# A change to a kernel

A Trainium2 kernel in raw Bass. Each change is traced through the code before it is run; then its result is given, and at the end why.

## The inputs

From the reference program:

~~~python
kernel_name = 'mk_cond_seq_d2_seqx_r4_63f1ce'
~~~

The reference program's inputs, by name, type and shape:

~~~text
x: float32 [64, 64, 256]
cond_256: float32 [64, 64]
L0_cond_attn_gamma_w: float32 [256, 64]
L0_cond_attn_beta_w: float32 [256, 64]
L0_cond_W_q: float32 [256, 256]
L0_cond_W_k: float32 [256, 256]
L0_cond_W_v: float32 [256, 256]
L0_cond_W_o: float32 [256, 256]
L0_cond_attn_alpha_w: float32 [256, 64]
L0_cond_ffn_gamma_w: float32 [256, 64]
L0_cond_ffn_beta_w: float32 [256, 64]
L0_cond_gate_w: float32 [1024, 256]
L0_cond_hidden_w: float32 [1024, 256]
L0_cond_out_w: float32 [256, 1024]
L0_cond_out_b: float32 [256]
L0_cond_ffn_alpha_w: float32 [256, 64]
L1_cond_weight: float32 [256]
L1_cond_bias: float32 [256]
L1_cond_lin_w: float32 [256, 64]
L1_cond_lin_b: float32 [256]
~~~

## The kernel

This version passes the check below. Parts that the changes do not touch are left out, as marked.

~~~python
from contextlib import ExitStack
import numpy as np
import concourse.bass as bass
from concourse import mybir
F32, F32R, BF16, I32 = mybir.dt.float32, mybir.dt.float32r, mybir.dt.bfloat16, mybir.dt.int32
ALU, ACT, AX = mybir.AluOpType, mybir.ActivationFunctionType, mybir.AxisListType
P = 128
B, L, D = 64, 64, 256
HEADS, DH = 16, 16
DT = 64
HID = 4 * D
KD = D // P
SEQ = 8
TOK = SEQ * L
GROUPS = B // SEQ
TT = TOK // P
G = 2
J = 4
CH = HID // P
SCALE = (HEADS / D) ** 0.5
EPS_RMS, EPS_LN = 1e-6, 1e-5
NEWTON = 3
# ... lines 23 to 29 stand in the diff
ZEROED = 1
HALF = TOK // 2
FIRST_DEN, FIRST_O, FIRST_PROJ = (7, 4), (6, 5), 0
FIRST_ORDER = tuple((h, part) for part in range(2) for h in range(2))
CUT_ON_DVE = (5,)
# ... lines 35 to 43 left out
C_END = C_SEL + G * SEQ * 2
# ... lines 45 to 56 left out
def build(nc, x, xT, condT, tabT, linT, linb, lnw, lnb, wqkT, wvT, woT, ghT, outT, outb_dram,
          consts, out):
    with ExitStack() as ctx:
        def sb(name, shape, dt=F32):
            return ctx.enter_context(nc.sbuf_tensor(name, shape, dt))
        def sem(name):
            return ctx.enter_context(nc.semaphore(name))
        cst = sb("cst", [P, C_END])
        sel = sb("sel", [P, G * SEQ, P], BF16)
        identb = sb("identb", [P, 64], BF16)
        wqk = sb("wqk", [P, 2, KD, 2 * D], F32R)
# ... lines 68 to 85 left out
        pt = sb("pt", [P, SEQ, J, L])
        x2n = sb("x2n", [P, TT, D])
        work_c = sb("work_c", [P, 2, TOK])
        x2g = sb("x2g", [P, KD, TOK])
        os_ = sb("os", [P, 2, G, TOK], F32R)
        x2 = sb("x2", [P, TT, D])
# ... lines 92 to 97 left out
        row_af = sb("row_af", [P, TT, D])
# ... lines 99 to 106 left out
        banks = ctx.enter_context(nc.psum_tensor("banks", [P, 8, 512], F32))
        rows_dram = nc.dram_tensor("rows_dram", [B, 4, D], F32, kind="Internal").ap()
        rs_dram = nc.dram_tensor("rs_dram", [GROUPS, TOK], F32, kind="Internal").ap()
        ident = cst[:, C_ID:C_ID + P]
        setup_area = pt[0:DT].rearrange("p b j q -> p (b j q)")
# ... lines 112 to 118 left out
        v_kept, v_swapped = (a[:, :, :].rearrange("p k n -> p (k n)") for a in (xn, work_c))
        max_t = banks[:, 6, :].bitcast(BF16)[:, 0:L]
        ld_tables, ld_lin, ld_x, ld_xt, ld_rs, ld_res, ld_aa, ld_af, ld_b, ld_shift = map(
            sem, ("ld_tables", "ld_lin", "ld_x", "ld_xt", "ld_rs", "ld_res", "ld_aa", "ld_af", "ld_b", "ld_shift"))
        ld_stage = [sem("ld_stage%d" % n) for n in range(9)]
        out_stored, rows_stored, rs_stored = map(sem, ("out_stored", "rows_stored", "rs_stored"))
        zeroed, selectors_ready = sem("zeroed"), sem("selectors_ready")
        tables_mm, rows_mm, tables_ready, identb_ready, setup_dve, setup_act, setup_pool = map(
            sem, ("tables_mm", "rows_mm", "tables_ready", "identb_ready", "setup_dve", "setup_act", "setup_pool"))
        stage_hi, stage_lo = sem("stage_hi"), sem("stage_lo")
        k_mm, q_mm, v_mm, s_mm, mt_mm, st_mm, den_mm, o_mm, xt_mm, op_mm, x2t_mm, gate_mm, hidden_mm, out_mm = map(
            sem, ("k_mm", "q_mm", "v_mm", "s_mm", "mt_mm", "st_mm", "den_mm", "o_mm", "xt_mm", "op_mm", "x2t_mm",
                  "gate_mm", "hidden_mm", "out_mm"))
        x0_steps, x0_hi, x0_lo = map(sem, ("x0_steps", "x0_hi", "x0_lo"))
        qpair_ready, ld_linw = sem("qpair_ready"), sem("ld_linw")
        k_ready, q_ready, v_out, v_moved, v_ready, max_ready, negmax_ready, p_ready = map(
            sem, ("k_ready", "q_ready", "v_out", "v_moved", "v_ready", "max_ready", "negmax_ready", "p_ready"))
        nt1_set, x_stats, norm1_steps, xs_scaled, xn_gamma, xn_scaled, xn_beta, xs_hi, xs_lo = map(
            sem, ("nt1_set", "x_stats", "norm1_steps", "xs_scaled", "xn_gamma", "xn_scaled", "xn_beta", "xs_hi", "xs_lo"))
        o_steps, o_hi, o_lo, x2_steps, x2_stats, norm2_steps, x2n_scaled = map(
            sem, ("o_steps", "o_hi", "o_lo", "x2_steps", "x2_stats", "norm2_steps", "x2n_scaled"))
        x2_gamma, x2_beta, x2s_hi, x2s_lo = map(sem, ("x2_gamma", "x2_beta", "x2s_hi", "x2s_lo"))
        first_beta = sem("first_beta")
        tanh_ready, h_steps, h_hi, h_lo = map(sem, ("tanh_ready", "h_steps", "h_hi", "h_lo"))
        x2_kept, x3_steps, ln_stats, ln_mean, ln_scaled, final_steps = map(
# ... lines 144 to 150 stand in the diff
        W = KD * TOK
        stage = (flat(x2n), flat(x2g)[:, 0:W // 2], flat(x2g)[:, W // 2:W], flat(x2), flat(act_t), flat(x2c),
                 flat(row_af), flat(row_b), flat(x2c))
        def ktiles(a):
            return a.rearrange("(k p) n -> p k n", p=P)
        chunks = [(ktiles(w), parts[:, 0], parts[:, 1]) for w, parts in ((wqkT, wqk), (wvT, wv), (woT, wo))]
        EARLY = len(chunks)
        for k in range(KD):
            for h in range(2):
                cols = slice(HID * h, HID * h + HID)
                chunks.append((ktiles(ghT)[:, k, cols], gh[:, 0, k, cols], gh[:, 1, k, cols]))
        for h in range(2):
            cs = slice(CH // 2 * h, CH // 2 * h + CH // 2)
            chunks.append((ktiles(outT)[:, cs], wout[:, 0, cs], wout[:, 1, cs]))
        def stage_view(n):
            shape = chunks[n][1].shape
            return stage[n] if len(shape) == 2 else stage[n].rearrange("p (a n) -> p a n", a=shape[1])
        def later(g):
            return not isinstance(g, int) or g > 0
        def is_last(g):
            return isinstance(g, int) and g == GROUPS - 1
        def rowed(g):
            return not isinstance(g, int) or g > 1
        def half_slot(a, n):
            s = n % 4
            return a[:, s // 2, ..., HALF * (s % 2):HALF * (s % 2) + HALF]
        def half_base(n):
# ... lines 178 to 183 stand in the diff
            return (4, 6, 4, 2)[n] if later(g) else 2 - 2 * (n // 2)
        def quarter(part):
            return slice(HALF * part, HALF * part + HALF)
        def bank_of_proj(g):
            return 6 if later(g) else FIRST_PROJ
        def bank_of_q(g):
            return 4 if later(g) else 0
        def bank_of_v(g):
            if not later(g):
                return 6
            return 2 if rowed(g) else 0
        def bank_of_k(g):
            return 4 if rowed(g) or not later(g) else 2
# ... lines 197 to 211 left out
        passes = [(k, a, b) for a, b in ((0, 0), (1, 0), (0, 1)) for k in range(KD)]
        RS = 1 + 3 * NEWTON
        XS, LS = TT + 1, 2 * TT + 1
        N2 = 1 + RS
        X2, X3, FS = 4, 2, 2
        block = ctx.enter_context(nc.Block())
        @block.sync
        def _(sp):
            def load_stage(n):
                if n == 8:
                    sp.wait_ge(stage_lo, 6)
                sp.dma_start(stage_view(n), chunks[n][0]).then_inc(ld_stage[n], 16)
# ... lines 224 to 239 left out
            def load_rs(g):
                sp.wait_ge(rs_stored, 16 * g - 16)
                sp.dma_start(rs_row[:, :], rs_in[g].to_broadcast([P, TOK])).then_inc(ld_rs, 16)
# ... lines 243 to 246 left out
            def load_rows(dst, r, g, done):
                for b in range(2):
                    sp.dma_start(dst[64 * b:64 * b + 64, :, :],
                                 rows_v[r][g][b:b + 1].to_broadcast([L, TT, D])).then_inc(done, 16)
            def load_aa(g):
                load_rows(row_aa, R_AA, g, ld_aa)
            def load_af(f):
                if later(f):
                    sp.wait_ge(x3_steps, X3 * f)
# ... lines 256 to 260 left out
            def load_shift(f):
                if later(f):
                    sp.wait_ge(final_steps, FS * f + (FS if is_last(f) else 0))
                load_rows(shift, R_SHIFT, f, ld_shift)
            def move_v(g):
                sp.wait_ge(v_out, 2 * g + 1)
                for e in range(2):
                    sp.dma_start(v_swapped[64 * e:64 * e + 64], v_kept[64 - 64 * e:128 - 64 * e])\
# ... lines 269 to 294 left out
            load_stage(8)
            move_v(1)
            def step(i, first=False):
                load_x(i + 1)
# ... lines 299 to 305 stand in the diff
                    load_b(0)
                load_xt(i + 1)
                if first:
                    sp.wait_ge(setup_pool, SETUP_SHIFT)
# ... lines 310 to 342 left out
        def _(pe):
            mm = nc.tensor.matmul
            def warm_up(operand, n, bank=1):
                for _ in range(n):
                    mm(banks[:, bank, :], operand[:, 0:P], operand, start=True, stop=True)
            def setup_tables(names):
                pe.wait_ge(ld_tables, LD_TABLE)
                for i, t in enumerate(names):
# ... lines 351 to 361 left out
            def transpose_x(g):
                pe.wait_ge(xs_scaled, 2 * g + 1)
                if later(g):
                    pe.wait_ge(k_ready, 4)
                steps = [(t, k) for t in range(TT) for k in range(KD)]
                for n, (t, k) in enumerate(steps):
                    if not later(g) and n == len(steps) // 2:
                        pe.wait_ge(xs_scaled, 2)
# ... lines 370 to 379 stand in the diff
                            pe.wait_ge(stage_lo, 1)
                        if b and m == ms[0]:
# ... lines 382 to 388 stand in the diff
                    pe.wait_ge(xs_hi, g + 1)
                else:
                    pe.wait_ge(stage_hi, 1)
                    pe.wait_ge(x0_hi, 1)
                project_qk(g, 1, 4, k_mm)
            def q_proj(g):
                if rowed(g):
                    pe.wait_ge(k_ready, 4 * g + 4)
                elif not later(g):
                    pe.wait_ge(tables_ready, 3)
                project_qk(g, 0, bank_of_q(g), q_mm)
            def v_proj(g):
                base = bank_of_v(g)
                if not later(g):
                    pe.wait_ge(stage_hi, 2)
                    pe.wait_ge(stage_lo, 2)
                elif not isinstance(g, int) or g > 1:
                    pe.wait_ge(h_steps, 2 * CH * (g - 1))
# ... lines 407 to 414 stand in the diff
                        last = mm(banks[:, base + t // 2, D * (t % 2):D * (t % 2) + D],
# ... lines 416 to 422 stand in the diff
                    if n == 0:
                        pe.wait_ge(q_ready, 2)
                    if n == 1:
                        pe.wait_ge(q_ready, 4)
# ... lines 427 to 436 left out
                if n == 0:
                    pe.wait_ge(k_ready, 4 * g + 2)
                h, base = n // 2, bank_of_s(g, n)
                for i in range(4):
                    b = 4 * (n % 2) + i
                    for half in range(2):
                        r = slice(64 * half, 64 * half + 64)
                        last = mm(banks[:, base + half, 2 * L * i:2 * L * i + 2 * L], qpar[r, h, b],
                                  kpair[r, h, :, L * b:L * b + L], start=True, stop=True)
                last.then_inc(s_mm, 1)
            def transpose_max(g):
                if not later(g):
                    pe.wait_ge(v_out, 1)
                for half in range(2):
                    for e in range(2):
                        r = slice(64 * e, 64 * e + 64)
                        rows = slice(64 * half + 32 * e, 64 * half + 32 * e + 32)
                        last = nc.tensor.transpose(max_t[rows, :], smax[r, half], identb[r, :])
                last.then_inc(mt_mm, 1)
            def score_region(base, i, half):
                return banks[:, base + half, 2 * L * i:2 * L * i + 2 * L]
            def add_max(g, n, start):
                h, base = n // 2, bank_of_st(g, n)
# ... lines 460 to 475 left out
            def wait_for_scores(g):
                pe.wait_ge(negmax_ready, g + 1)
                pe.wait_ge(qpair_ready, 4 * g + 4)
                pe.wait_ge(k_ready, 4 * g + 4)
            def first_scores(m):
                h, part = FIRST_ORDER[m]
                n = 2 * h + part
                if m == 0:
                    pe.wait_ge(selectors_ready, 1)
                    wait_for_scores(0)
                elif m >= 2:
                    pe.wait_ge(p_ready, m - 1)
                products(0, n, True)
                add_max(0, n, False).then_inc(st_mm, 1)
            def scores(g, h):
                if h == 0:
                    wait_for_scores(g)
                else:
                    fed = 3 if is_last(g) else 5
                    pe.wait_ge(p_ready, 4 * g + 1)
                    pe.wait_ge(h_steps, 2 * CH * (g - 1) + 2 * fed)
# ... lines 497 to 500 left out
            def attend(g, h):
# ... lines 502 to 507 left out
                for j in range(J):
                    last = mm(banks[32 * j:32 * j + 32, den_bank, :], cst[:, C_BLK:C_BLK + 32], pt[:, :, j, :],
                              start=True, stop=True)
                last.then_inc(den_mm, 1)
                for b in range(SEQ):
                    for j in range(J):
                        last = mm(banks[32 * j:32 * j + 32, o_bank, L * b:L * b + L], vblk[:, b, J * h + j],
                                  pt[:, b, j, :], start=True, stop=True)
                last.then_inc(o_mm, 1)
            def first_sums(m):
                h, part = FIRST_ORDER[m]
                pe.wait_ge(p_ready, m + 1)
                if part:
                    pe.wait_ge(recip_first, h + 1)
                elif h:
# ... lines 523 to 529 stand in the diff
                if m == 0:
                    pe.wait_ge(v_ready, 4)
                if part:
                    pe.wait_ge(o_steps, h + 1)
                for b in range(4):
# ... lines 535 to 541 stand in the diff
                    for n in ns:
                        k, a, b = passes[n]
                        last = mm(banks[:, bank_of_proj(g) + t // 2, D * (t % 2):D * (t % 2) + D],
                                  os_[:, b, k, P * t:P * t + P], wo[:, a, k, :],
                                  start=(n == 0 and t % 2 == 0), stop=(n == 5 and t % 2 == 1))
# ... lines 547 to 562 stand in the diff
                tile(1, range(4))
                pe.wait_ge(o_lo, 2 * g + 2)
                tile(0, range(4, 6))
                tile(1, range(4, 6)).then_inc(op_mm, 1)
                tile(2, range(6))
                tile(3, range(6)).then_inc(op_mm, 1)
            def transpose_x2(g):
                for t in range(TT):
                    pe.wait_ge(x2n_scaled, TT * g + t + 1)
                    for k in range(KD):
                        last = nc.tensor.transpose(banks[:, 6 + k, P * t:P * t + P],
                                                   x2n[:, t, P * k:P * k + P], ident)
                        if t == TT - 1:
                            last.then_inc(x2t_mm, 1)
            def gate_hidden(f, c, alternate=False):
                base, back = (2 + 2 * (c % 2), 2) if alternate else (2, 1)
                if c == 0:
                    if not later(f):
                        pe.wait_ge(stage_lo, EARLY + 4)
                    if not alternate:
                        pe.wait_ge(v_out, 2 * f + 2)
# ... lines 584 to 589 stand in the diff
                for part, n in steps:
                    k, a, b = passes[n]
                    if c >= back and part and n == 0:
                        pe.wait_ge(h_steps, 2 * CH * f + 2 * (c - back) + 2)
                    if c == 0 and part == 0 and n == 1:
# ... lines 595 to 602 left out
            def ffn_out(f, c):
                if c == 0 and later(f):
                    pe.wait_ge(x3_steps, X3 * f)
                if c == 0 and not is_last(f):
                    pe.wait_ge(v_out, 2 * (f + 1) + 1)
                if not later(f) and c % (CH // 2) == 0:
                    pe.wait_ge(stage_lo, EARLY + 5 + c // (CH // 2))
                pe.wait_ge(h_hi, CH * f + c + 1)
                for a, b in ((0, 0), (1, 0), (0, 1)):
                    if b:
                        pe.wait_ge(h_lo, CH * f + c + 1)
                    for t in range(TT):
                        last = mm(banks[:, t // 2, D * (t % 2):D * (t % 2) + D], hs[:, c % 2, b, P * t:P * t + P],
                                  wout[:, a, c, :], start=(c == 0 and a == b and t % 2 == 0),
                                  stop=(c == CH - 1 and b == 1 and t % 2 == 1))
                last.then_inc(out_mm, 1)
            def gate_hidden_half(g, blocks):
# ... lines 620 to 623 left out
                for n, part, i in steps:
                    base, half, c = half_base(n), n // CH, n % CH
                    if i == 0 and n >= LAG:
                        pe.wait_ge(h_steps, 2 * CH * g + 2 * (n - LAG) + part + 1)
                    elif i == 0 and n > 0 and part == 0:
                        pe.wait_ge(h_steps, 2 * CH * g - 2 * (2 - n))
                    k, a, b = passes[i]
# ... lines 631 to 633 left out
                    last = mm(banks[:, base + part, 0:HALF], gh[:, a, k, w:w + P],
                              x2s[:, b, k, HALF * half:HALF * half + HALF], start=(i == 0), stop=(i == 5))
                    if i == 5:
                        last.then_inc((gate_mm, hidden_mm)[part], 1)
            def ffn_out_half(g, n):
                half, c = n // CH, n % CH
                h = half_slot(hs, n)
                if n == 0:
                    pe.wait_ge(x3_steps, X3 * g)
                pe.wait_ge(h_hi, CH * g + n + 1)
                for a, b in ((0, 0), (1, 0), (0, 1)):
                    if b:
                        pe.wait_ge(h_lo, CH * g + n + 1)
                    for t in range(2):
                        last = mm(banks[:, half, D * t:D * t + D], h[:, b, P * t:P * t + P], wout[:, a, c, :],
                                  start=(c == 0 and a == b and t == 0), stop=(c == CH - 1 and b == 1 and t == 1))
                last.then_inc(out_mm, 1)
            def head(g):
                if rowed(g):
                    k_proj(g)
# ... lines 654 to 666 stand in the diff
                v_proj(0)
                scores_for_max(0, 0)
                scores_for_max(0, 1)
                scores_for_max(0, 2)
                pe.wait_ge(v_out, 1)
                warm_up(wqk[:, 0, 0], WARM_LAST_MAX, 7)
                scores_for_max(0, 3)
                transpose_x(1)
                warm_up(wqk[:, 0, 0], WARM_MAX, 7)
                pe.wait_ge(max_ready, 4)
                pe.wait_ge(identb_ready, 2)
                transpose_max(0)
# ... lines 679 to 692 stand in the diff
                f = g - 1
# ... lines 694 to 701 stand in the diff
                scores_for_max(g, 3)
                gate_hidden(f, 2)
                pe.wait_ge(max_ready, 4 * g + 4)
                ffn_out(f, 1)
# ... lines 706 to 722 left out
            def last(g):
# ... lines 724 to 727 left out
                v_rest(g)
# ... lines 729 to 777 left out
        def _(act):
            def cut_hi(n):
                act.wait_ge(ld_stage[n], 16)
                nc.scalar.activation(chunks[n][1], stage_view(n), ACT.Copy).then_inc(stage_hi, 1)
            def setup_identity():
                act.wait_ge(ld_tables, LD_TABLE)
                for e in range(2):
                    nc.scalar.activation(identb[64 * e:64 * e + 64, :], ident[64 * e:64 * e + 64, 64 * e:64 * e + 64],
                                         ACT.Copy).then_inc(identb_ready, 1)
            def x0_split():
                for k, done in ((0, x0_hi), (1, xs_hi)):
                    act.wait_ge(x0_steps, 2 * k + 2)
                    nc.scalar.activation(xs[:, 0, k], xn[:, k, :], ACT.Copy).then_inc(done, 1)
            def xs_split(g):
                act.wait_ge(xn_beta, g)
                nc.scalar.activation(xs[:, 0], xn[:, :, :], ACT.Copy).then_inc(xs_hi, 1)
# ... lines 794 to 796 left out
            def pair_k(g, js):
                act.wait_ge(k_mm, g + 1)
                for j in js:
                    nc.scalar.activation(kpair[:, :, j, :], banks[:, bank_of_k(g):bank_of_k(g) + 2, :], ACT.Copy,
                                         scale=cst[:, C_PAIR + j:C_PAIR + j + 1]).then_inc(k_ready, 1)
            def par_k(g):
                base = bank_of_k(g)
                for e in range(2):
                    nc.scalar.activation(kpar[:, :, :, e, :], by_seq(banks[:, base:base + 2, :]), ACT.Copy,
                                         scale=cst[:, C_PAR + e:C_PAR + e + 1]).then_inc(k_ready, 1)
            def pair_q(g):
                base = bank_of_q(g)
                act.wait_ge(q_mm, g + 1)
                for h in (1, 0):
                    if h == 0:
                        act.wait_ge(q_ready, 4 * g + 2)
# ... lines 813 to 822 stand in the diff
                base = -(V_EARLY // 2) if rest else bank_of_v(g)
                src = banks[:, base + tiles[0] // 2:base + tiles[-1] // 2 + 1, :].rearrange("p k n -> p (k n)")
                skip = D * (tiles[0] % 2)
                nc.scalar.activation(v_kept[:, D * tiles[0]:D * (tiles[-1] + 1)], src[:, skip:skip + D * len(tiles)],
                                     ACT.Copy).then_inc(v_out, 1)
            def place_v(g, src, same):
                by_tile = vblk[:, :, :, :, :].rearrange("p (t s) j e d -> p t s j e d", s=2)
                v = src.rearrange("p (t j e d) -> p t j e d", t=TT, e=2, d=DH)
                for e in range(2):
                    r = slice(64 * e, 64 * e + 64)
                    nc.scalar.activation(by_tile[r, :, e if same else 1 - e, :, e, :], v[r, :, :, e, :], ACT.Copy)\
                        .then_inc(v_ready, 1)
            def place_v_kept(g):
                act.wait_ge(v_out, 2 * g + 1)
                place_v(g, v_kept, True)
# ... lines 838 to 840 left out
            def tanh(f, c, base=2):
                act.wait_ge(gate_mm, CH * f + c + 1)
                if c >= 2 or later(f):
                    act.wait_ge(h_lo, CH * f + c - 1)
                nc.scalar.activation(act_t[:, c % 2, :], banks[:, base, :], ACT.Tanh, scale=0.5)\
                    .then_inc(tanh_ready, 1)
            def hidden_hi(f, c):
                act.wait_ge(h_steps, 2 * CH * f + 2 * c + 2)
                if c >= 2 or later(f):
                    act.wait_ge(out_mm, CH * f + c - 1)
                nc.scalar.activation(hs[:, c % 2, 0, :], act_t[:, c % 2, :], ACT.Copy).then_inc(h_hi, 1)
            def first_exp(m):
# ... lines 853 to 866 stand in the diff
                act.wait_ge(o_steps, 4 * g + 2 * h + 2)
                nc.scalar.activation(os_[:, 0, h, :], work_c[:, 1, :], ACT.Copy).then_inc(o_hi, 1)
            def first_o_split(m):
                h, part = FIRST_ORDER[m]
                act.wait_ge(o_steps, m + 1)
                nc.scalar.activation(os_[:, 0, h, quarter(part)], work_c[:, 1, quarter(h)], ACT.Copy)\
                    .then_inc(o_hi if part else o_hi_first, 1)
            def x2_split(g):
                for k in range(KD):
                    if later(g):
# ... lines 877 to 879 left out
                    nc.scalar.activation(x2s[:, 0, k], x2g[:, k, :], ACT.Copy).then_inc(x2s_hi, 1)
# ... lines 881 to 886 left out
            def feed_half(g, n):
                a = half_slot(act_t, n)
                free = CH * g + n - 3 if n >= 4 else CH * g - 1 + n // 2
                act.wait_ge(gate_mm, CH * g + n + 1)
                act.wait_ge(h_lo, free)
                nc.scalar.activation(a, banks[:, half_base(n), 0:HALF], ACT.Tanh, scale=0.5).then_inc(tanh_ready, 1)
                act.wait_ge(h_steps, 2 * CH * g + 2 * n + 2)
                act.wait_ge(out_mm, free)
                nc.scalar.activation(half_slot(hs, n)[:, 0, :], a, ACT.Copy).then_inc(h_hi, 1)
            def feed(f, c, base=2):
                tanh(f, c, base)
# ... lines 898 to 907 stand in the diff
                cut_hi(0)
                cut_hi(1)
                setup_identity()
                x0_split()
                nc.scalar.activation(sel[:, :, :].rearrange("p c (e k) -> p (c e) k", e=2),
                                     cst[:, C_SEL:C_SEL + 2 * G * SEQ].unsqueeze(2).to_broadcast([P, 2 * G * SEQ, L]),
                                     ACT.Copy).then_inc(selectors_ready, 1)
# ... lines 915 to 920 left out
                keep_v(0)
                par_k(0)
                act.wait_ge(zeroed, ZEROED)
                place_v_kept(0)
                cut_hi(4)
# ... lines 926 to 943 stand in the diff
                if not later(f):
                    cut_hi(8)
                feed(f, 2)
                place_v_swapped(g)
# ... lines 948 to 964 left out
            def last(g):
                f = g - 1
                feed(f, 0)
                keep_v(g, rest=True)
# ... lines 969 to 989 left out
                act.wait_ge(hidden_mm, CH * g)
# ... lines 991 to 1007 left out
        def _(dve):
# ... lines 1009 to 1041 left out
            def square_sum(x, scratch, total, done):
                V.tensor_tensor_reduce(out=scratch, in0=x, in1=x, scale=1.0, scalar=0.0, op0=ALU.mult, op1=ALU.add,
                                       accum_out=total).then_inc(done, 1)
# ... lines 1045 to 1076 left out
            def x0_split():
                for k, hi, n, lo in ((0, x0_hi, 1, x0_lo), (1, xs_hi, 1, xs_lo)):
                    dve.wait_ge(hi, n)
                    V.tensor_tensor(xs[:, 1, k], xn[:, k, :], xs[:, 0, k].bitcast(F32), ALU.subtract).then_inc(lo, 1)
            def q_out(g):
                base = bank_of_q(g)
                dve.wait_ge(q_mm, g + 1)
# ... lines 1084 to 1100 left out
            def normalise(g, h):
# ... lines 1102 to 1110 left out
                if h:
                    dve.wait_ge(o_hi, 2 * g + 1)
                    dve.wait_ge(o_lo, 2 * g + 1)
# ... lines 1114 to 1124 left out
            def first_product(m):
                h, part = FIRST_ORDER[m]
                dve.wait_ge(recip_first, m + 1)
                if part:
                    dve.wait_ge(o_mm, h + 1)
                    dve.wait_ge(o_hi_first, h + 1)
                    dve.wait_ge(o_lo_first, h + 1)
                else:
                    dve.wait_ge(o_first, h + 1)
                V.tensor_tensor(work_c[:, 1, quarter(h)], banks[:, FIRST_O[h], quarter(part)],
                                work_c[:, 0, quarter(h)], ALU.mult).then_inc(o_steps, 1)
            def cut_hi(n):
                dve.wait_ge(ld_stage[n], 16)
                V.tensor_copy(chunks[n][1], stage_view(n)).then_inc(stage_hi_dve, 1)
# ... lines 1139 to 1145 left out
            def residual1_half(g, half):
                tiles = slice(2 * half, 2 * half + 2)
                dve.wait_ge(op_mm, 2 * g + half + 1)
                o = banks[:, bank_of_proj(g) + half, :].rearrange("p (t n) -> p t n", t=2)
                V.tensor_tensor(o, o, row_aa[:, tiles, :], ALU.mult).then_inc(x2_steps, 1)
                dve.wait_ge(x2_steps, X2 * g + 2 * half + 1)
                V.tensor_tensor(x2[:, tiles, :], o, xres[:, tiles, :], ALU.add).then_inc(x2_steps, 1)
# ... lines 1153 to 1157 left out
            def norm2(g):
                v, y, t = (nt2[:, i, :] for i in range(3))
                dve.wait_ge(x2_stats, TT * g + TT)
# ... lines 1161 to 1163 left out
                for t in range(TT):
                    V.tensor_scalar(x2n[:, t, :], x2[:, t, :], nt2[:, 1, t:t + 1], None, ALU.mult)\
                        .then_inc(x2n_scaled, 1)
# ... lines 1167 to 1175 left out
            def feed(f, c, base=2):
                a = act_t[:, c % 2, :]
                dve.wait_ge(tanh_ready, CH * f + c + 1)
                V.scalar_tensor_tensor(out=a, in0=a, scalar=1.0, in1=banks[:, base, :], op0=ALU.add,
                                       op1=ALU.mult).then_inc(h_steps, 1)
                dve.wait_ge(h_steps, 2 * CH * f + 2 * c + 1)
                dve.wait_ge(hidden_mm, CH * f + c + 1)
# ... lines 1183 to 1186 left out
            def residual2(f):
# ... lines 1188 to 1190 left out
                dve.wait_ge(out_mm, CH * f + CH)
                y = x3_banks()
                V.tensor_tensor(y, y, row_af[:, :, :], ALU.mult).then_inc(x3_steps, 1)
                dve.wait_ge(x3_steps, X3 * f + 1)
                dve.wait_ge(x2_kept, f + 1)
                V.tensor_tensor(final[:, :, :], y, x2c[:, :, :], ALU.add).then_inc(x3_steps, 1)
            def feed_half(g, n):
                a = half_slot(act_t, n)
                base = half_base(n)
                dve.wait_ge(tanh_ready, CH * g + n + 1)
                V.scalar_tensor_tensor(out=a, in0=a, scalar=1.0, in1=banks[:, base, 0:HALF], op0=ALU.add,
                                       op1=ALU.mult).then_inc(h_steps, 1)
                dve.wait_ge(h_steps, 2 * CH * g + 2 * n + 1)
                dve.wait_ge(hidden_mm, CH * g + n + 1)
                V.scalar_tensor_tensor(out=a, in0=a, scalar=0.5, in1=banks[:, base + 1, 0:HALF], op0=ALU.mult,
                                       op1=ALU.mult).then_inc(h_steps, 1)
            def alpha_half(g, h):
                dve.wait_ge(ld_af, 32 * g + 32)
                dve.wait_ge(out_mm, CH * g + CH * h + CH)
                y = x3_half(h)
                V.tensor_tensor(y, y, row_af[:, 2 * h:2 * h + 2, :], ALU.mult).then_inc(x3_steps, 1)
            def add_half(g, h):
                dve.wait_ge(x3_steps, X3 * g + 2 * h + 1)
                dve.wait_ge(x2_kept, g + h + 1)
                y = x3_half(h)
                V.tensor_tensor(y, y, x2c[:, 2 * h:2 * h + 2, :], ALU.add).then_inc(x3_steps, 1)
            def sums_half(g, h):
                dve.wait_ge(x3_steps, X3 * g + 2 * h + 2)
                for t in range(2):
                    V.bn_stats(stat[:, 2 * h + t, :], x3_half(h)[:, t, :]).then_inc(ln_stats, 1)
            def stats_half(g, h):
                tiles = slice(2 * h, 2 * h + 2)
                done = LS * g + 5 * h
                dve.wait_ge(ln_stats, done + 2)
# ... lines 1225 to 1227 left out
                dve.wait_ge(ln_stats, done + 4)
# ... lines 1229 to 1239 left out
            def finish_half(g):
                x3 = x3_half(1)
                for t in range(2):
                    V.scalar_tensor_tensor(out=x3[:, t, :], in0=x3[:, t, :], scalar=mv[:, 2 + t, 0:1],
                                           in1=w2[:, :], op0=ALU.subtract, op1=ALU.mult).then_inc(last_dve, 1)
# ... lines 1245 to 1255 left out
            def first():
                setup_rows()
                setup_weights()
                dve.wait_ge(stage_lo, 1)
# ... lines 1260 to 1286 left out
            def main(g, ln=True):
# ... lines 1288 to 1298 left out
                if ln:
                    dve.wait_ge(x3_steps, X3 * g - X3)
# ... lines 1301 to 1317 left out
            def layer_norm(f, n):
                dve.wait_ge(x3_steps, X3 * (f + 1))
# ... lines 1320 to 1324 left out
            def last(g):
# ... lines 1326 to 1348 left out
                for n in range(1, BLOCKS):
                    feed_half(g, n)
                    if n == 3:
                        dve.wait_ge(x3_steps, X3 * g)
# ... lines 1353 to 1407 left out
        def _(pool):
            tt = nc.gpsimd.tensor_tensor
            def gamma_xn(g):
                pool.wait_ge(ld_xt, 16 * g - 16)
                tt(by_seq(xn[:, :, :]), by_seq(xn[:, :, :]), table(GA, g), ALU.mult).then_inc(xn_gamma, 1)
# ... lines 1413 to 1417 left out
            def shift_xn(g):
                pool.wait_ge(xn_scaled, g - 1)
                tt(by_seq(xn[:, :, :]), by_seq(xn[:, :, :]), table(BA, g), ALU.add).then_inc(xn_beta, 1)
            def xs_split(g):
                pool.wait_ge(xs_hi, g + 1)
                tt(xs[:, 1], xn[:, :, :], xs[:, 0].bitcast(F32), ALU.subtract).then_inc(xs_lo, 1)
            def o_split(g, h):
                pool.wait_ge(o_hi, 2 * g + h + 1)
                tt(os_[:, 1, h, :], work_c[:, 1, :], os_[:, 0, h, :].bitcast(F32), ALU.subtract).then_inc(o_lo, 1)
            def first_o_split(m):
                h, part = FIRST_ORDER[m]
                pool.wait_ge(o_hi if part else o_hi_first, h + 1)
                cols = quarter(part)
                tt(os_[:, 1, h, cols], work_c[:, 1, quarter(h)], os_[:, 0, h, cols].bitcast(F32), ALU.subtract)\
                    .then_inc(o_lo if part else o_lo_first, 1)
            def beta_x2(g):
                for k in range(KD if later(g) else 1):
                    pool.wait_ge(x2_gamma, KD * g + k + 1)
                    tt(by_token(x2g[:, k, :]), by_token(x2g[:, k, :]), table(BF, g, k), ALU.add).then_inc(x2_beta, 1)
            def x2_split(g):
                for k in range(KD):
                    pool.wait_ge(x2s_hi, KD * g + k + 1)
                    tt(x2s[:, 1, k], x2g[:, k, :], x2s[:, 0, k].bitcast(F32), ALU.subtract).then_inc(x2s_lo, 1)
            def keep_x2(f):
                if later(f):
                    pool.wait_ge(x3_steps, X3 * f)
                else:
                    pool.wait_ge(stage_lo, len(chunks))
                pool.wait_ge(ld_b, 32 * f + 32)
                pool.wait_ge(x2_steps, X2 * f + X2)
                tt(x2c[:, :, :], x2[:, :, :], row_b[:, :, :], ALU.add).then_inc(x2_kept, 1)
            def finish_shift():
                pool.wait_ge(setup_act, 1)
                tt(cvec, cvec, lnb_b[0:B], ALU.add).then_inc(setup_pool, 1)
                pool.wait_ge(setup_pool, 1)
                tt(cvec, cvec, lnw_b[0:B], ALU.mult).then_inc(setup_pool, 1)
                pool.wait_ge(setup_pool, 2)
                tt(cvec, cvec, lnb_b[0:B], ALU.add).then_inc(setup_pool, 1)
            def weight_x3(f):
                pool.wait_ge(ln_scaled, TT * f + TT)
                tt(final[:, :, :], final[:, :, :], w2[:, :].unsqueeze(1).to_broadcast([P, TT, D]), ALU.mult)\
                    .then_inc(final_steps, 1)
            def shift_x3(f):
                pool.wait_ge(final_steps, FS * f + 1)
                pool.wait_ge(ld_shift, 32 * f + 32)
                tt(final[:, :, :], final[:, :, :], shift[:, :, :], ALU.add).then_inc(final_steps, 1)
            def hidden_lo(f, c):
                pool.wait_ge(h_hi, CH * f + c + 1)
                tt(hs[:, c % 2, 1, :], act_t[:, c % 2, :], hs[:, c % 2, 0, :].bitcast(F32), ALU.subtract)\
                    .then_inc(h_lo, 1)
            w2_half = w2[:, :].unsqueeze(1).to_broadcast([P, 2, D])
            def hidden_lo_half(g, n):
                pool.wait_ge(h_hi, CH * g + n + 1)
                h = half_slot(hs, n)
                tt(h[:, 1, :], half_slot(act_t, n), h[:, 0, :].bitcast(F32), ALU.subtract).then_inc(h_lo, 1)
            def keep_half(g, h):
                tiles = slice(2 * h, 2 * h + 2)
                pool.wait_ge(x3_steps, X3 * g)
                pool.wait_ge(ld_b, 32 * g + 32)
                pool.wait_ge(x2_steps, X2 * g + X2)
                tt(x2c[:, tiles, :], x2[:, tiles, :], row_b[:, tiles, :], ALU.add).then_inc(x2_kept, 1)
            def weight_half(f, h):
                tiles = slice(2 * h, 2 * h + 2)
                pool.wait_ge(ln_scaled, TT * f + 2 * h + 2)
                tt(final[:, tiles, :], final[:, tiles, :], w2_half, ALU.mult).then_inc(final_steps, 1)
            def shift_half(f, h):
                tiles = slice(2 * h, 2 * h + 2)
                pool.wait_ge(final_steps, FS * f + 2 * h + 1)
                pool.wait_ge(ld_shift, 32 * f + 32)
                tt(final[:, tiles, :], final[:, tiles, :], shift[:, tiles, :], ALU.add).then_inc(final_steps, 1)
            def cut_lo(n):
                if n in CUT_ON_DVE:
                    pool.wait_ge(stage_hi_dve, n - CUT_ON_DVE[0] + 1)
# ... lines 1491 to 1496 stand in the diff
                pool.wait_ge(xs_lo, 1)
                cut_lo(1)
                pool.wait_ge(norm1_steps, RS * 2)
                tt(xtok[:, :, :], xtok[:, :, :], nt1[:, 1, 0, :].unsqueeze(2).to_broadcast([P, TT, D]),
                   ALU.mult).then_inc(xs_scaled, 1)
                cut_lo(2)
                cut_lo(3)
                finish_shift()
# ... lines 1505 to 1516 stand in the diff
                    cut_lo(8)
                hidden_lo(f, 1)
                if later(f):
                    keep_x2(f)
                hidden_lo(f, 2)
                hidden_lo(f, 3)
                if not later(f):
# ... lines 1524 to 1536 left out
                pool.wait_ge(x2n_scaled, TT * (g + 1))
# ... lines 1538 to 1541 left out
            def last(g):
# ... lines 1543 to 1567 left out
                tt(final[:, 0:2, :], final[:, 0:2, :], w2_half, ALU.mult).then_inc(last_pool, 1)
                pool.wait_ge(last_pool, 1)
                pool.wait_ge(ld_shift, 32 * g + 32)
                tt(final[:, 0:2, :], final[:, 0:2, :], shift[:, 0:2, :], ALU.add).then_inc(last_pool, 1)
# ... lines 1572 to 1610 left out
~~~

## The check

Each version is built for the chip and then run in the instruction-level simulator with its race detector on. The run must end, and the outputs must be finite and agree with the reference within bounds. A version can fail by a data race, a semaphore race, a deadlock, NaN or inf, wrong values, a read of memory that it has not written, or a refusal by the build. The simulator fills memory that was never written with NaN and refuses most reads of bytes that still belong to an earlier tile.

## Change 1, to the kernel above

~~~diff
--- before.py
+++ after.py
@@ -23,7 +23,7 @@
 LD_TABLE = 16 * 3
 LD_SHIFT = 16 * 4
 SETUP_TANH, SETUP_ALPHAS, SETUP_SHIFT = 1, 4, 3
-WARM_LOADS, WARM_LAST_MAX, WARM_MAX, WARM_NORM = 3, 2, 2, 4
+WARM_LOADS, WARM_LAST_MAX, WARM_MAX, WARM_NORM = 3, 2, 2, 3
 BLOCKS = 2 * CH
 LAG = 3
 V_EARLY = 3
@@ -144,7 +144,7 @@
             sem, ("x2_kept", "x3_steps", "ln_stats", "ln_mean", "ln_scaled", "final_steps"))
         den_first, o_first, recip_first, o_hi_first, o_lo_first = map(
             sem, ("den_first", "o_first", "recip_first", "o_hi_first", "o_lo_first"))
-        stage_hi_dve = sem("stage_hi_dve")
+        stage_hi_dve, stage_lo_rest = sem("stage_hi_dve"), sem("stage_lo_rest")
         last_dve, last_pool = sem("last_dve"), sem("last_pool")
         def flat(a):
             return a[:, :, :].rearrange("p a n -> p (a n)")
@@ -178,6 +178,10 @@
             return (6, 2, 4)[n % 3]
         def x3_half(h):
             return banks[:, h, :].rearrange("p (t n) -> p t n", t=2)
+        p_more = [flat(a).rearrange("p (b j q) -> p b j q", b=4, j=J) for a in (x2, x2g)]
+        def p_first(m):
+            h, part = FIRST_ORDER[m]
+            return p_more[h] if part else pt[:, 4 * h:4 * h + 4]
         def bank_of_s(g, n):
             return 6 - 2 * (n % 2) if later(g) else 2 - 2 * (n % 2)
         def bank_of_st(g, n):
@@ -299,7 +303,7 @@
                 load_res(i)
                 load_aa(i)
                 if first:
-                    sp.wait_ge(stage_lo, 7)
+                    sp.wait_ge(stage_lo_rest, 1)
                 load_af(i - 1)
                 if first:
                     sp.wait_ge(stage_lo, 8)
@@ -370,10 +374,11 @@
                     last = nc.tensor.transpose(banks[:, 4 + k, P * t:P * t + P],
                                                xtok[:, t, P * k:P * k + P], ident)
                 last.then_inc(xt_mm, 1)
-            def project_qk(g, which, base, done, ms=range(G)):
+            def project_qk(g, which, base, done, ms=range(G), ns=range(6)):
                 for m in ms:
                     c = D * which + P * m
-                    for n, (k, a, b) in enumerate(passes):
+                    for n in ns:
+                        k, a, b = passes[n]
                         if not later(g) and which and m == 0 and n == 1:
                             pe.wait_ge(xs_hi, 1)
                         if not later(g) and which and m == 0 and n == 2:
@@ -382,7 +387,7 @@
                             pe.wait_ge(xs_lo, g + 1)
                         last = mm(banks[:, base + m, :], wqk[:, a, k, c:c + P], xs[:, b, k, :],
                                   start=(n == 0), stop=(n == 5))
-                if ms[-1] == G - 1:
+                if ms[-1] == G - 1 and ns[-1] == 5:
                     last.then_inc(done, 1)
             def k_proj(g):
                 if later(g):
@@ -407,8 +412,6 @@
                 else:
                     pe.wait_ge(x2_steps, X2)
                 project_v(base, range(V_EARLY if later(g) else TT))
-                if not rowed(g) and later(g):
-                    project_v(base, range(V_EARLY, TT))
             def project_v(base, tiles):
                 for t in tiles:
                     for n, (k, a, b) in enumerate(passes):
@@ -416,7 +419,10 @@
                                   xs[:, a, k, P * t:P * t + P], wv[:, b, k, :], start=(n == 0), stop=(n == 5))
                 last.then_inc(v_mm, 1)
             def v_rest(g):
-                pe.wait_ge(x3_steps, X3 * (g - 1))
+                if rowed(g):
+                    pe.wait_ge(x3_steps, X3 * (g - 1))
+                else:
+                    pe.wait_ge(v_out, 2)
                 project_v(-(V_EARLY // 2), range(V_EARLY, TT))
             def scores_for_max(g, n):
                 if not later(g):
@@ -523,7 +529,7 @@
                     pe.wait_ge(xn_beta, 1)
                 for j in range(J):
                     last = mm(banks[32 * j:32 * j + 32, FIRST_DEN[h], quarter(part)], cst[:, C_BLK:C_BLK + 32],
-                              pt[:, 4 * h:4 * h + 4, j, :], start=True, stop=True)
+                              p_first(m)[:, :, j, :], start=True, stop=True)
                 last.then_inc(den_mm if part else den_first, 1)
             def first_values(m):
                 h, part = FIRST_ORDER[m]
@@ -535,7 +541,7 @@
                     n = 4 * part + b
                     for j in range(J):
                         last = mm(banks[32 * j:32 * j + 32, FIRST_O[h], L * n:L * n + L], vblk[:, n, J * h + j],
-                                  pt[:, 4 * h + b, j, :], start=True, stop=True)
+                                  p_first(m)[:, b, j, :], start=True, stop=True)
                 last.then_inc(o_mm if part else o_first, 1)
             def o_proj(g):
                 def tile(t, ns):
@@ -547,16 +553,21 @@
                     return last
                 if not later(g):
                     pe.wait_ge(stage_lo, 3)
-                    for half, hi, lo in ((0, o_hi_first, o_lo_first), (1, o_hi, o_lo)):
-                        pe.wait_ge(hi, 2)
-                        tile(2 * half, range(4))
-                        tile(2 * half + 1, range(4))
-                        if not half:
-                            pe.wait_ge(xs_hi, 2)
-                            project_qk(1, 1, bank_of_k(1), k_mm, (0,))
-                        pe.wait_ge(lo, 2)
-                        tile(2 * half, range(4, 6))
-                        tile(2 * half + 1, range(4, 6)).then_inc(op_mm, 1)
+                    pe.wait_ge(o_hi_first, 2)
+                    tile(0, range(4))
+                    tile(1, range(4))
+                    pe.wait_ge(xs_hi, 2)
+                    project_qk(1, 1, bank_of_k(1), k_mm, (0,), range(4))
+                    pe.wait_ge(o_lo_first, 2)
+                    tile(0, range(4, 6))
+                    tile(1, range(4, 6)).then_inc(op_mm, 1)
+                    project_qk(1, 1, bank_of_k(1), k_mm, (0,), range(4, 6))
+                    pe.wait_ge(o_hi, 2)
+                    tile(2, range(4))
+                    tile(3, range(4))
+                    pe.wait_ge(o_lo, 2)
+                    tile(2, range(4, 6))
+                    tile(3, range(4, 6)).then_inc(op_mm, 1)
                     return
                 pe.wait_ge(o_hi, 2 * g + 2)
                 tile(0, range(4))
@@ -584,6 +595,8 @@
                     pe.wait_ge(x2s_hi, KD * f + 1)
                 elif c >= back:
                     pe.wait_ge(h_steps, 2 * CH * f + 2 * (c - back) + 1)
+                if c == CH // 2 and not later(f):
+                    pe.wait_ge(stage_lo_rest, 1)
                 steps = [(part, n) for part in range(2) for n in range(6)]
                 if c == 0:
                     steps.sort(key=lambda step: step[1] >= 4)
@@ -654,13 +667,16 @@
                 else:
                     project_qk(g, 1, bank_of_k(g), k_mm, (1,))
                 v_proj(g)
-                if not rowed(g):
-                    pe.wait_ge(x2_stats, TT)
-                    warm_up(wqk[:, 0, 0], WARM_NORM, 7)
-                transpose_x2(g - 1)
                 if rowed(g):
+                    transpose_x2(g - 1)
                     ffn_out(g - 2, CH - 1)
-                q_proj(g)
+                    q_proj(g)
+                else:
+                    project_qk(g, 0, bank_of_q(g), q_mm, (0,))
+                    transpose_x2(g - 1)
+                    project_qk(g, 0, bank_of_q(g), q_mm, (1,))
+                    pe.wait_ge(k_ready, 4 * g + 4)
+                    warm_up(wqk[:, 0, 0], WARM_NORM, bank_of_k(g))
             def first():
                 k_proj(0)
                 q_proj(0)
@@ -679,14 +695,14 @@
                 first_scores(0)
                 first_scores(1)
                 first_sums(0)
+                first_scores(2)
+                first_sums(1)
+                first_scores(3)
                 first_values(0)
-                first_sums(1)
-                first_scores(2)
                 first_values(1)
-                first_scores(3)
                 first_sums(2)
+                first_sums(3)
                 first_values(2)
-                first_sums(3)
                 first_values(3)
                 o_proj(0)
             def main(g):
@@ -694,8 +710,7 @@
                 gate_hidden(f, 0)
                 scores_for_max(g, 0)
                 scores_for_max(g, 1)
-                if rowed(g):
-                    v_rest(g)
+                v_rest(g)
                 gate_hidden(f, 1)
                 ffn_out(f, 0)
                 scores_for_max(g, 2)
@@ -813,10 +828,6 @@
                     for j in range(2):
                         nc.scalar.activation(qpair[:, h, j, :], banks[:, base + h, :], ACT.Copy,
                                              scale=cst[:, C_PAIR + j:C_PAIR + j + 1]).then_inc(qpair_ready, 1)
-            def keep_v_second():
-                act.wait_ge(v_mm, 3)
-                nc.scalar.activation(v_kept[:, :], banks[:, bank_of_v(1):bank_of_v(1) + 2, :]
-                                     .rearrange("p k n -> p (k n)"), ACT.Copy).then_inc(v_out, 2)
             def keep_v(g, rest=False):
                 act.wait_ge(v_mm, 2 * g + 1 if rest or not later(g) else 2 * g)
                 tiles = range(V_EARLY, TT) if rest else range(V_EARLY if later(g) else TT)
@@ -853,14 +864,15 @@
                 h, part = FIRST_ORDER[m]
                 act.wait_ge(st_mm, m + 1)
                 if part:
-                    act.wait_ge(o_first, h + 1)
-                exp_of(bank_of_st(0, 2 * h + part), 4 * h)
+                    act.wait_ge(stage_lo, EARLY + 1 - h)
+                exp_of(bank_of_st(0, 2 * h + part), p_first(m))
             def exp(g, n):
                 act.wait_ge(st_mm, 4 * g + n + 1)
                 act.wait_ge(o_mm, 2 * g + n // 2)
-                exp_of(bank_of_st(g, n), 4 * (n % 2))
-            def exp_of(base, b):
-                nc.scalar.activation(pt[:, b:b + 4].rearrange("p b (a j) q -> p a b (j q)", a=2),
+                b = 4 * (n % 2)
+                exp_of(bank_of_st(g, n), pt[:, b:b + 4])
+            def exp_of(base, p):
+                nc.scalar.activation(p.rearrange("p b (a j) q -> p a b (j q)", a=2),
                                      banks[:, base:base + 2, :].rearrange("p a (b n) -> p a b n", b=4), ACT.Exp,
                                      scale=SCALE).then_inc(p_ready, 1)
             def o_split(g, h):
@@ -898,10 +910,7 @@
                 hidden_hi(f, c)
             def head(g):
                 k_out(g)
-                if rowed(g):
-                    keep_v(g)
-                else:
-                    keep_v_second()
+                keep_v(g)
                 x2_split(g - 1)
                 pair_q(g)
             def first():
@@ -926,18 +935,19 @@
                 place_v_swapped(0)
                 first_exp(0)
                 first_exp(1)
+                first_exp(2)
                 xs_split(1)
-                first_exp(2)
+                first_exp(3)
+                first_o_split(0)
+                first_o_split(1)
                 cut_hi(6)
-                first_exp(3)
-                for m in range(4):
-                    first_o_split(m)
+                first_o_split(2)
+                first_o_split(3)
                 cut_hi(7)
             def main(g, ln=True):
                 f = g - 1
                 feed(f, 0)
-                if rowed(g):
-                    keep_v(g, rest=True)
+                keep_v(g, rest=True)
                 tanh(f, 1)
                 place_v_kept(g)
                 hidden_hi(f, 1)
@@ -1491,6 +1501,10 @@
                 else:
                     pool.wait_ge(stage_hi, n + 1 - (len(CUT_ON_DVE) if n > CUT_ON_DVE[0] else 0))
                 tt(chunks[n][2], stage_view(n), chunks[n][1].bitcast(F32), ALU.subtract).then_inc(stage_lo, 1)
+            def cut_lo_half(n, half):
+                pool.wait_ge(stage_hi, n)
+                cols = slice(TOK * half, TOK * half + TOK)
+                return tt(chunks[n][2][:, cols], stage_view(n)[:, cols], chunks[n][1][:, cols].bitcast(F32), ALU.subtract)
             def first():
                 nc.gpsimd.memset(vblk[:, :, :, :, :], 0.0).then_inc(zeroed, 1)
                 cut_lo(0)
@@ -1505,12 +1519,14 @@
                 cut_lo(4)
                 cut_lo(5)
                 xs_split(1)
-                cut_lo(6)
                 for m in range(4):
                     first_o_split(m)
+                pool.wait_ge(x2n_scaled, TT)
+                cut_lo_half(6, 0).then_inc(stage_lo, 1)
             def main(g, ln=True):
                 f = g - 1
                 if not later(f):
+                    cut_lo_half(6, 1).then_inc(stage_lo_rest, 1)
                     cut_lo(7)
                 hidden_lo(f, 0)
                 if not later(f):
~~~

### Trace

1. Hunks in order.
 - `WARM_NORM` 4 to 3: a count of dummy matmuls.
 - New semaphore `stage_lo_rest`.
 - `p_more` views `x2` and `x2g` as [P,4,4,64]; `p_first(m)` picks `pt` or one of these.
 - SP waits `stage_lo_rest` 1 before `load_af(0)`, in place of `stage_lo` 7.
 - `project_qk` takes `ns`; `done` is raised only when `ns[-1] == 5`.
 - `v_proj(1)` makes tiles 0-2 only; `v_rest(1)` makes tile 3 in bank 0 after `v_out` 2.
 - `first_sums`, `first_values` and `first_exp` use `p_first`; `exp_of` takes an AP.
 - `o_proj(0)` splits the K projection of group 1 (bank 2) into passes 0-3 and 4-5.
 - `gate_hidden(0, 4)` waits `stage_lo_rest`.
 - `head(1)` splits the Q projection (banks 4, 5) around `transpose_x2(0)` and warms bank 2.
 - `first()` on PE and ACT is reordered; `keep_v_second` goes.
 - Pool cuts chunk 6 in two halves, the first after `x2n_scaled` 4.

2. Shapes of `p_more`. `x2` is 4*256 = 1024 floats and `x2g` is 2*512 = 1024; the view needs 4*4*64 = 1024. Both are F32, as `pt` is. A slice `[:, :, j, :]` has 4*64 = 256 columns, the width of `quarter(part)`. With m=2 (h=0, part=1) the buffer is `x2`; with m=3 it is `x2g`. For part 0, `pt[:, 4*h:4*h+4]` is the old place. All are legal PE and ACT operands in SBUF.

3. Are `x2` and `x2g` free when `first_exp` writes? `stage[3]` is `x2`; `stage[1]` and `stage[2]` are the halves of `x2g`. m=2 waits `stage_lo` 3+1-0 = 4, so `cut_lo(3)` is done, and it waited for the high cut through `stage_hi`. m=3 waits `stage_lo` 3, so `cut_lo(2)` is done. Pool reaches `cut_lo(3)` after `norm1_steps` and high cuts, none of which needs exp 2, as far as printed. A scratch use in the norm of group 1 would end before Pool's `xs_scaled`, which `transpose_x(1)` awaits on PE before any score of the second pass.

4. Who overwrites them next? `residual1_half(0, half)` writes `x2` after `op_mm` 1. That increment sits on a matmul issued after `first_values(3)`, and the Trainium skill (TensorE) says matmuls start and complete in program order. `x2g` is refilled from the transposes of `head(1)`, later still. `pt` is no longer rewritten inside group 0, so dropping the `o_first` wait in `first_exp` loses nothing; DVE still waits `o_first` itself.

5. PE order in `first()`: scores 0, 1, sums 0, scores 2, sums 1, scores 3, values 0, 1, sums 2, 3, values 2, 3. Scores 2 writes banks 2,3 after `p_ready` 1 (exp 0 read them); scores 3 writes banks 0,1 after `p_ready` 2. Sums 0 writes bank 7, sums 1 bank 4 (after `xn_beta` 1), values 0 bank 6, values 1 bank 5. Sums 2 waits `recip_first` 1, sums 3 waits 2; values 2 and 3 wait `o_steps` 1 and 2. Each second half enters a bank whose first half DVE has read.

6. Can that order close a cycle? ACT runs exp 0, 1, 2, `xs_split(1)`, exp 3. Exp 2 needs `st_mm` 3, issued before sums 1, so it does not need `xn_beta`. `xs_split(1)` needs `xn_beta` 1. Exp 3 needs scores 3, after sums 1. Sums 1 now precedes values 0: if DVE did product 0 before producing `xn_beta` 1, PE and DVE would block each other. Pool's printed `first()` contains no `shift_xn(1)`, so the producer is elsewhere, in lines left out. That order stays open. Other placements are sound: sums 3 before values 2 needs exp 3 and reciprocals 0 and 1, and products 0 and 1 need values 0 and 1, already issued.

7. ACT and Pool afterwards. `first_o_split(0)` and `(1)` come before `cut_hi(6)`, and products 2 and 3 wait `o_hi_first` and `o_lo_first`. Pool runs `xs_split(1)` (`xs_hi` 2), four splits, then waits `x2n_scaled` 4. That needs `op_mm`, which needs those splits only. No cycle.

8. `o_proj(0)`. Tiles 0,1 accumulate in bank 0; K passes 0-3 go to bank 2, then tiles 0,1 finish, then K passes 4-5. Bank 2 was read by exp 2, awaited in sums 2 through `p_ready` 3. The groups lie in different banks, so no `first_mm` clears another's bits. Passes 4,5 have b=1 and `m == ms[0]`, so the `xs_lo` 2 wait applies; Pool's `xs_split(1)` precedes the splits already awaited. With `ms=(0,)`, `k_mm` is not raised; `head(1)` raises it with `(1,)`.

9. V of group 1. `v_proj(1)` waits `x2_steps` 4 and writes tiles 0-2 in banks 0,1: `v_mm` 2. `keep_v(1)` waits 2, copies 768 columns, `v_out` goes 1 to 2. `v_rest(1)` waits `v_out` 2, base -1, tile 3 lands in bank 0 columns 256-511: `v_mm` 3. `keep_v(1, rest=True)` reads banks 0:1, skip 256, into `v_kept[768:1024]`: `v_out` 3. `ffn_out(0, 0)` waits `v_out` 3 before writing banks 0,1. `gate_hidden(0, 0)` waits 2, which follows `k_out(1)` in ACT's order.

10. Does SP's `move_v(1)` (waits `v_out` 3) now block something needed earlier? `v_out` 3 needs `gate_hidden(0,0)`, scores 0,1, `v_rest`, and ACT's `feed(0,0)`. These need chunks 0-7, loaded before `load_stage(8)` as far as the order shows. `load_af(0)` and `load_b(0)` serve `residual2(0)` and `keep_x2(0)`, after all eight blocks or after `hidden_lo(0,3)`. `cut_hi(8)` reads a load issued before `move_v(1)`. No cycle in the printed lines.

11. Counts of `stage_lo`: chunks 0-5 give 6; half 0 of chunk 6 gives 7; `stage_lo_rest` 1; `cut_lo(7)` gives 8; `cut_lo(8)` gives 9. `load_stage(8)` waits 6, `gate_hidden(0,0)` waits 7, `load_b(0)` and `ffn_out(0,0)` wait 8, `ffn_out(0,4)` and `keep_x2(0)` wait 9. `cut_lo_half(6, ·)` waits `stage_hi` 6, the old value 7-1.

12. Is the second half used early? It holds columns 1536-2047 of `gh` at k=1. The column formula of `gate_hidden` is left out; with blocks of 128 per part, c=0..3 stay in the first 512 and c=4 waits `stage_lo_rest`. `load_af(0)` overwrites `row_af` after half 1. Half 0 ran earlier on Pool, and each core takes its next instruction only after its share of the last, with the same partition rows, so half 1 complete on all cores implies half 0 complete.

13. `head(1)`. Q writes bank 4 then 5 around transposes into 6 and 7; banks 4-7 were last read by reciprocals and products before `x2_steps` 4. `q_mm` rises once, after m=1. The warm-up writes bank 2 after `k_ready` 8, when K has been read, and `gate_hidden(0,0)` restarts that bank with a fresh group. `k_ready` 8 needs `k_mm` 2, raised earlier on PE.

14. Weighing. The riskiest new access is exp 2 and 3 into `x2` and `x2g`; it is closed by `act.wait_ge(stage_lo, EARLY + 1 - h)` before and by `op_mm` after. The one open place is the DVE order of `xn_beta` 1 against product 0, which would be a deadlock. No printed line shows it, so a pass is forecast.

Verdict before the run: it passes the check (chance of passing: 83 in 100).

### Result

The version passed the check. It also gave the right result on a Trainium2 chip.

## Why change 1 passed

A near version failed with a data race:

~~~text
RaceCondition: Single-core race (core 0)
WRITE(row_af) without proper synchronization with prior op READ(row_af) which is Pool instruction #26, but this WRITE is only synchronized with Pool instructions through #25. The current op is SDMA packets on HWDGE queue of SP (qSPDynamicHW) engines 0,1,2,3,4,5,6,7,8,9,10,11,12,13,14,15 (#31 on engine 0).
Prior Instruction I-4211 :  PL TensorTensor wait:S[stage_hi]>=6 out=[dt.float32r@gh_set+7680:[[8192, 128], [1, 512]]] in=[dt.float32@row_af_set+512:[[1024, 128], [1, 512]], dt.float32@gh_set+3584:[[8192, 128], [1, 512]]] op=AluOpType.subtract  update:S[stage_lo_rest]++1
[cut]
~~~

From that version to this one:

~~~diff
--- before.py
+++ after.py
@@ -304,5 +304,5 @@
                 load_aa(i)
                 if first:
-                    sp.wait_ge(stage_lo, 7)
+                    sp.wait_ge(stage_lo_rest, 1)
                 load_af(i - 1)
                 if first:
~~~

The place most easily broken is the staging area of chunk 6. `stage[6]` is `flat(row_af)`, which `load_af(0)` later overwrites by DMA. The passing code cut that chunk in one Pool instruction, so `stage_lo` 7 meant that all of `row_af` had been read.

Now chunks 0 to 5 give 6 and `cut_lo_half(6, 0)` gives 7. The second half is read in `main` and raises only `stage_lo_rest`. `sp.wait_ge(stage_lo_rest, 1)` before `load_af(i - 1)` therefore keeps the DMA behind both reads. The halves follow each other on Pool over the same partitions, so the second one's completion also covers the first.

The near version differs in this line alone: it waits for `stage_lo` 7. Its message names the pair: a Pool read of `row_af_set+512`, waiting `S[stage_hi]>=6` and updating `stage_lo_rest`, against an SP-queue DMA write of `row_af`, synchronized with Pool only through #25 while the read is #26. The output offset 7680 is 4096 + 2048 + 1536, the low part at k=1 from column 1536, hence `cut_lo_half(6, 1)`.

The rule comes from the code and the message: a semaphore value covers only the reads finished when it is raised. The race is shown by the simulator; its effect on a chip is not run.

The trace in hindsight. The forecast was right. Steps 11 and 12 decide it: 11 recounts `stage_lo` with the half cut as the seventh increment, and 12 sees that `load_af(0)` overwrites `row_af` after half 1. Step 14 ranks the exp writes into `x2` and `x2g` as riskier; the near run failed at `row_af`.

Step 7 is false in "needs those splits only": `op_mm` also stands behind `pe.wait_ge(stage_lo, 3)`, `pe.wait_ge(xs_hi, 2)` and, inside the K projection, `xs_lo` 2. These are raised earlier, so no cycle follows.

Step 3 rested partly on left-out norm lines, step 6 on the unprinted producer of `xn_beta` 1, and step 12 on an unprinted column formula. The pass settles the open deadlock doubt of step 6.

To carry over. When one cut of a staging buffer is split in two and the second half signals another semaphore, recount every wait on the old value, and check that the DMA which reuses the buffer waits for the last half's read.
